# A change to a kernel

A Trainium2 kernel in raw Bass. Each change is traced through the code before it is run; then its result is given, and at the end why.

## The inputs

The reference program's inputs, by name, type and shape:

~~~text
L0_attn_x: float32 [8, 512, 128]
L0_attn_Wq: float32 [128, 128]
L0_attn_Wk: float32 [128, 128]
L0_attn_Wv: float32 [128, 128]
L0_attn_Wbeta: float32 [128, 4]
L0_attn_Wo: float32 [128, 128]
L0_attn_g_norm: float32 [32]
L0_ffn_ln1_g: float32 [128]
L0_ffn_ln1_b: float32 [128]
L0_ffn_ln2_g: float32 [128]
L0_ffn_ln2_b: float32 [128]
L0_ffn_wq: float32 [128, 128]
L0_ffn_bq: float32 [128]
L0_ffn_wk: float32 [128, 128]
L0_ffn_bk: float32 [128]
L0_ffn_wv: float32 [128, 128]
L0_ffn_bv: float32 [128]
L0_ffn_wo: float32 [128, 128]
L0_ffn_bo: float32 [128]
L0_ffn_gate_w: float32 [128, 8]
L0_ffn_gate_b: float32 [8]
L0_ffn_w1: float32 [8, 128, 512]
L0_ffn_b1: float32 [8, 512]
L0_ffn_w2: float32 [8, 512, 128]
L0_ffn_b2: float32 [8, 128]
L1_attn_w_qkv: float32 [128, 3072]
L1_attn_w_out: float32 [1024, 128]
L1_attn_b_out: float32 [128]
L1_attn_ln_gamma: float32 [128]
L1_attn_ln_beta: float32 [128]
L1_ffn_w_freq_real: float32 [128, 128]
L1_ffn_w_freq_imag: float32 [128, 128]
L1_ffn_bias: float32 [128]
~~~

## The kernel

This version passes the check below. Parts that the changes do not touch are left out, as marked.

~~~python
from contextlib import ExitStack
import numpy as np
import concourse.bass as bass
from concourse import mybir
F32 = mybir.dt.float32
F16 = mybir.dt.float16
ALU = mybir.AluOpType
ACT = mybir.ActivationFunctionType
AX = mybir.AxisListType.X
P = 128
B, N, D = 8, 512, 128
NT = N // P
T = B * NT
# ... lines 14 to 23 left out
def wait_ge(eng, sem, value, apart=None):
    eng.wait_ge(sem, value)
    if apart is not None:
        eng.sem_inc(apart, 1)
# ... lines 28 to 30 left out
    def __init__(self, sem, per, credit=0, unit=1):
        self.sem, self.per, self.credit, self.unit = sem, per, credit, unit
    def made(self, it, k):
        return (it * self.per + (k + 1 + self.credit)) * self.unit
# ... lines 35 to 39 left out
        self.eng, self.sem, self.per, self.it, self.n = eng, sem, per, it, 0
    def did(self, ins):
        ins.then_inc(self.sem, 1)
        self.n += 1
    def settle(self, apart=None):
        wait_ge(self.eng, self.sem, self.it * self.per + self.n, apart)
    def close(self):
        assert self.n == self.per, (self.n, self.per)
def bc(ap, n):
    return ap.unsqueeze(len(ap.shape)).broadcast_to([*ap.shape, n])
HA, DA = 4, 32
CH = N // DA
LB = DA // 2
LN_EPS = 1e-5
RMS_EPS = 1e-5
NORM_GROUPS = ((0, 1), (1, 4), (4, B))
def over_chunks(mask):
    return mask[:, :].unsqueeze(1).broadcast_to([P, CH, DA])
def delta_front(nc, g, ins, scratch):
    with ExitStack() as ctx:
        sb = lambda name, shape: ctx.enter_context(nc.sbuf_tensor(name, shape, F32))
        sem = phase_semaphores(nc, ctx, "_a")
        pb = lambda name, *shape: ctx.enter_context(nc.psum_tensor(name + "_ps_a", [P, *shape], F32))
# ... lines 63 to 65 left out
        stats, mv = sb("stats_a", [P, T, 6]), sb("mv_a", [P, T, 2])
        var_eps, rstd, shift = sb("var_eps_a", [P, T]), sb("rstd_a", [P, T]), sb("shift_a", [P, T])
# ... lines 68 to 74 left out
        own, w_loaded, w_ready, built, zeroed = sem("own"), sem("w_a_loaded"), sem("w_ready"), sem("built"), sem("zeroed")
        eye, inv_ready = sem("inv_eye"), [sem(f"inv_ready{i}") for i in range(2)]
        x_loaded = [sem(f"x_loaded{b}") for b in range(B)]
        made = lambda name, per=1: Product(sem(name), per)
        moments, rstd_ready, shift_ready, xn_ready = made("moments"), made("rstd_ready"), made("shift_ready"), made("xn_ready", NT)
# ... lines 80 to 86 left out
        group_of = lambda b: [n for n, (first, end) in enumerate(NORM_GROUPS) if first <= b < end][0]
# ... lines 88 to 166 left out
            def did(ins_):
                ins_.then_inc(own, 1)
                mine[0] += 1
            def settle():
                dve.wait_ge(own, mine[0])
            def take_moments(n):
                first, end = NORM_GROUPS[n]
                for b in range(first, end):
                    dve.wait_ge(x_loaded[b], 16)
                    for k in range(b * NT, (b + 1) * NT):
                        did(dve.bn_stats(stats[:, k, :], g.x[:, k, :]))
                settle()
                for k in range(first * NT, end * NT):
                    did(dve.bn_aggr(mv[:, k, :], stats[:, k, :]))
                settle()
                tiles = slice(first * NT, end * NT)
                dve.tensor_scalar(var_eps[:, tiles], mv[:, tiles, 1], LN_EPS, None, ALU.add).then_inc(moments.sem, 1)
            def centre(n):
                tiles = slice(NORM_GROUPS[n][0] * NT, NORM_GROUPS[n][1] * NT)
                dve.wait_ge(rstd_ready.sem, rstd_ready.made(n, 0))
                dve.scalar_tensor_tensor(out=shift[:, tiles], in0=mv[:, tiles, 0], scalar=-1.0, in1=rstd[:, tiles],
                                         op0=ALU.mult, op1=ALU.mult).then_inc(shift_ready.sem, 1)
# ... lines 189 to 216 left out
            def normalise(b):
                k, q = g.rhs[:, b, :, DA:2 * DA], raw[:, b % 2, 0, :, :]
                dve.wait_ge(inv_norm_ready.sem, inv_norm_ready.made(b, 0))
                dve.tensor_tensor(k, raw[:, b % 2, 1, :, :], bc(inv_norm[:, b % 2, 1, :], DA), ALU.mult).then_inc(normed.sem, 1)
                dve.tensor_tensor(q, q, bc(inv_norm[:, b % 2, 0, :], DA), ALU.mult).then_inc(normed.sem, 1)
                dve.wait_ge(normed.sem, normed.made(b, 0))
                did(dve.transpose(g.kqT[:, b, :, 0, :], k))
                dve.wait_ge(normed.sem, normed.made(b, 1))
                settle()
                dve.transpose(g.kqT[:, b, :, 1, :], q).then_inc(kqT_ready.sem, 1)
# ... lines 227 to 281 left out
            def centre(b):
                act.wait_ge(shift_ready.sem, shift_ready.made(group_of(b), 0))
                if b >= 2:
                    act.wait_ge(xT_ps.sem, xT_ps.made(b - 2, 0))
                for k in range(NT):
                    tile = b * NT + k
                    act.activation(xn[:, b % 2, k, :], g.x[:, tile, :], ACT.Identity, bias=shift[:, tile:tile + 1],
                                   scale=rstd[:, tile:tile + 1]).then_inc(xn_ready.sem, 1)
# ... lines 290 to 384 left out
def delta_solve(nc, g, scratch):
    with ExitStack() as ctx:
        sb = lambda name, shape: ctx.enter_context(nc.sbuf_tensor(name, shape, F32))
        sem = phase_semaphores(nc, ctx, "_s")
        pb = lambda name: ctx.enter_context(nc.psum_tensor(name + "_ps_s", [P, 4, N], F32))
        y_bank, z_bank = pb("y"), pb("z")
        y, z, w = sb("y_s", [P, 2, CH, 2 * DA]), sb("z_s", [P, 2, CH, 2 * DA]), sb("w_s", [P, 2, CH, DA])
        weighted, cross, rhs = sb("weighted", [P, 2, CH, DA]), sb("cross_s", [P, 2, CH, DA]), sb("rhs_s", [P, 2, CH, 2 * DA])
        made = lambda name, per=1: Product(sem(name), per)
# ... lines 394 to 397 left out
        HC = CH // 2
# ... lines 399 to 477 left out
def delta_scan(nc, g):
    with ExitStack() as ctx:
        sb = lambda name, shape: ctx.enter_context(nc.sbuf_tensor(name, shape, F32))
        sem = phase_semaphores(nc, ctx, "_r")
        pb = lambda name: ctx.enter_context(nc.psum_tensor(name + "_ps_r", [P, B, DA], F32))
# ... lines 483 to 485 left out
        made = lambda name, per=1: Product(sem(name), per)
# ... lines 487 to 545 left out
def delta_out(nc, g, ins):
    with ExitStack() as ctx:
        sb = lambda name, shape: ctx.enter_context(nc.sbuf_tensor(name, shape, F32))
        sem = phase_semaphores(nc, ctx, "_o")
        out_bank = [ctx.enter_context(nc.psum_tensor(f"out{i}_ps_o", [P, NT, D], F32)) for i in range(2)]
# ... lines 551 to 553 left out
        w_loaded, wo_ready, own = sem("wo_a_loaded"), sem("wo_a_ready"), sem("own")
        made = lambda name, per=1: Product(sem(name), per)
# ... lines 556 to 580 left out
            def did(ins_):
                ins_.then_inc(own, 1)
                mine[0] += 1
                dve.wait_ge(own, mine[0])
# ... lines 585 to 590 left out
            def normalise(b):
                dve.wait_ge(inv_rms_ready.sem, inv_rms_ready.made(b, 0))
                did(dve.tensor_tensor(on[:, b % 2, :, :], o(b), bc(inv_rms[:, b % 2, :], DA), ALU.mult))
                if b >= 2:
                    dve.wait_ge(out_ps.sem, out_ps.made(b - 2, 0))
                dve.transpose(oT[:, b % 2, :, :], on[:, b % 2, :, :]).then_inc(oT_ready.sem, 1)
# ... lines 597 to 624 left out
        self.scale = float(width) ** -0.5
        assert len(pairs) * width <= SHIFT_ROW and HG * HEAD_ROWS == P and width <= HEAD_ROWS
HG = 4
HEAD_ROWS = P // HG
SHIFT_ROW = 96
RING = 4
EXP_LAG, PV_LAG, OUT_LAG = 2, 3, 4
TILES = HG * NT
L0_ATT = Attention("l0", 16, 8, ((0, 0), (0, 1), (0, 2), (1, 0), (1, 1), (2, 0)))
L1_ATT = Attention("l1", 32, 32, ((0, 0), (0, 1), (1, 0)))
def attention(nc, g, a, scratch, w_out, out, addend):
    W, M, U = a.width, a.total, a.groups
    with ExitStack() as ctx:
        sb = lambda name, shape, dt=F32: ctx.enter_context(nc.sbuf_tensor(f"{name}_{a.name}", shape, dt))
        sem = phase_semaphores(nc, ctx, "_" + a.name)
        pb = lambda name: ctx.enter_context(nc.psum_tensor(f"{name}_{a.name}", [P, N], F32))
        max_ps, exp_ps = [pb(f"max{i}") for i in range(2)], [pb(f"exp{i}") for i in range(3)]
        pv_bank, sums_bank, y_bank = pb("pv_bank"), pb("sums_bank"), pb("y_bank")
# ... lines 643 to 646 left out
        ones = sb("ones", [P, HEAD_ROWS])
        maxima = sb("maxima", [P, 2, NT, HG])
        shift = sb("shift", [TILES, 2, P], F16)
# ... lines 650 to 656 left out
        made = lambda name, per=1: Product(sem(name), per)
        max_tile = made("max_tile", TILES)
        max_taken = made("max_taken", TILES)
        maxT_ps, shift_ready = made("maxT_ps"), made("shift_ready")
# ... lines 661 to 715 left out
        def _(pool):
# ... lines 717 to 719 left out
            pool.affine_select(out=rows, in_=rows, compare_op=ALU.not_equal, fill=1.0, base=0,
                               pattern=[[0, RING], [-1, HG], [0, N]], channel_multiplier=1).then_inc(cleared, 1)
# ... lines 722 to 736 left out
        def _(dve):
# ... lines 738 to 743 left out
            def step(turn, s):
                n = turn * U + s
                for at in range(TILES):
# ... lines 747 to 765 left out
                    if at == TILES - 1 and s == OUT_LAG - 1 and exists(turn, s, OUT_LAG):
                        dve.wait_ge(y_ps.sem, y_ps.made(n - OUT_LAG, 0))
                        tiles = bass.ds((turn - 1) * NT, NT)
# ... lines 769 to 772 left out
        def _(act):
            def step(turn, s):
                n = turn * U + s
                for at in range(TILES):
                    if exists(turn, s, EXP_LAG):
# ... lines 778 to 781 left out
                        act.activation(probs[:, i, at // NT, at % NT, :], exp_ps[exp_bank(s, at)][:, :], ACT.Exp,
                                       scale=a.scale).then_inc(prob_tile.sem, 1)
# ... lines 784 to 791 left out
                    if at == 4 and exists(turn, s, 1):
                        act.wait_ge(maxT_ps.sem, maxT_ps.made(n - 1, 0))
                        act.activation(shift[:, (s - 1) % 2, :], sums_bank[0:TILES, 0:P], ACT.Copy,
                                       scale=-1.0).then_inc(shift_ready.sem, 1)
            stream(act, step)
        @block.tensor
        def _(pe):
            pe.wait_ge(cleared, 2)
            def step(turn, s):
                n = turn * U + s
                for at in range(TILES):
# ... lines 803 to 812 left out
                    if exists(turn, s, EXP_LAG):
# ... lines 814 to 816 left out
                        before = [t for t in range(at) if exp_bank(s, t) == exp_bank(s, at)]
                        if before:
                            pe.wait_ge(prob_tile.sem, prob_tile.made(m, before[-1]))
                        elif exists(turn, s, EXP_LAG + 1):
                            before = [t for t in range(TILES) if exp_bank(s - 1, t) == exp_bank(s, at)]
# ... lines 822 to 877 left out
HALVES = 2
# ... lines 879 to 883 left out
def attention_l0(nc, g, scratch):
    a = L0_ATT
    W, M, U, HH = a.width, a.total, a.groups, HG // HALVES
    assert U == RING and L0_ROWS < PAIR_ROWS and OUT_LAG <= U
    with ExitStack() as ctx:
        sb = lambda name, shape, dt=F32: ctx.enter_context(nc.sbuf_tensor(name + "_l0", shape, dt))
        sem = phase_semaphores(nc, ctx, "_l0")
        pb = lambda name, *shape: ctx.enter_context(nc.psum_tensor(name + "_l0", [P, *shape], F32))
# ... lines 892 to 896 left out
        maxima, shift = sb("maxima", [P, 2, HALVES, NT, HH]), sb("shift", [TILES, 2, P], F16)
# ... lines 898 to 903 left out
        made = lambda name, per=1: Product(sem(name), per)
        max_pair, max_taken = made("max_pair", L0_PAIRS), made("max_taken", L0_PAIRS)
        maxT_ps, shift_ready = made("maxT_ps"), made("shift_ready")
# ... lines 907 to 966 left out
        def _(pool):
            pool.memset(picks[:, :, :], 0.0).then_inc(picks_built, 1)
            pool.wait_ge(picks_built, 1)
            pool.affine_select(out=picks[:, :, :], in_=picks[:, :, :], compare_op=ALU.not_equal, fill=1.0, base=0,
                               pattern=[[-1, HH], [0, N]], channel_multiplier=1).then_inc(picks_built, 1)
        @block.vector
        def _(dve):
            dve.memset(pv_bank[:, :], 0.0).then_inc(cleared, 1)
            def step(turn, s):
                n = turn * U + s
                for p in range(L0_PAIRS):
# ... lines 978 to 991 left out
                    if p == 0 and closes_batch(turn, s, OUT_LAG + 2):
                        dve.wait_ge(y_ps.sem, turn - 1)
                        tiles = bass.ds((turn - 2) * NT, NT)
# ... lines 995 to 998 left out
        def _(act):
            def step(turn, s):
                n = turn * U + s
                for p in range(L0_PAIRS):
                    hh, k = p // NT, p % NT
                    for half in range(HALVES):
                        at = HALVES * p + half
                        if exists(turn, s, EXP_LAG):
# ... lines 1007 to 1010 left out
                            act.activation(probs[:, i, HALVES * hh + half, k, :], exp_ps[half][:, :], ACT.Exp,
                                           scale=a.scale).then_inc(prob_tile.sem, 1)
                        if at == 6 and exists(turn, s, 1):
                            act.wait_ge(maxT_ps.sem, maxT_ps.made(n - 1, 0))
                            act.activation(shift[:, (s - 1) % 2, :], misc[0:TILES, 0:P], ACT.Copy,
                                           scale=-1.0).then_inc(shift_ready.sem, 1)
# ... lines 1017 to 1105 left out
def prep_l0(nc, g, ins, scratch):
    a = L0_ATT
    with ExitStack() as ctx:
        sb = lambda name, shape, dt=F32: ctx.enter_context(nc.sbuf_tensor(name + "_c", shape, dt))
        sem = phase_semaphores(nc, ctx, "_c")
        pb = lambda name: ctx.enter_context(nc.psum_tensor(name + "_ps_c", [P, N], F32))
        znT_bank, qk_bank, v_bank = pb("znT"), [pb("q"), pb("k")], pb("v")
        w = sb("w", [P, 3, D])
        col = sb("col", [P, 4])
        bv = sb("bv", [P, D])
        stats, mv, var_eps, rstd = sb("stats", [P, NT, 6]), sb("mv", [P, NT, 2]), sb("var_eps", [P, 2, NT]), sb("rstd", [P, 2, NT])
        zn, hT = sb("zn", [P, NT, D]), sb("hT", [P, N])
# ... lines 1118 to 1123 left out
        own, own_z, w_loaded = sem("own"), sem("own_z"), sem("w_loaded")
        made = lambda name, per=1, credit=0, unit=1: Product(sem(name), per, credit, unit)
        moments, rstd_ready = made("moments", 2), made("rstd_ready", 2)
        zn_ready, znT_ps, hT_ready = made("zn_ready", NT), made("znT_ps", 1), made("hT_ready", 1)
# ... lines 1128 to 1161 left out
        def _(pool):
            pool.memset(v[:, :, :, :, a.width:L0_V], 1.0).then_inc(ones_built, 1)
            pool.wait_ge(w_loaded, 16 * 9)
            with pool.Fori(0, B) as b:
                for i in range(2):
                    pool.wait_ge(moments.sem, moments.made(b, i))
                    pool.tensor_tensor(rstd[:, i, :], var_eps[:, i, :], g.minus_half[:, 0:NT], ALU.pow).then_inc(rstd_ready.sem, 1)
                for k in range(NT):
                    pool.wait_ge(zn_ready.sem, zn_ready.made(b, k))
# ... lines 1171 to 1173 left out
        def _(dve):
            dve.wait_ge(w_loaded, 16 * 9)
            dve.sem_inc(v_ready.sem, NT)
            def moments_of(rows, me, i):
                for k in range(NT):
                    me.did(dve.bn_stats(stats[:, k, :], rows(k)))
                me.settle(g.passed)
                for k in range(NT):
                    me.did(dve.bn_aggr(mv[:, k, :], stats[:, k, :]))
                me.settle()
                dve.tensor_scalar(var_eps[:, i, :], mv[:, :, 1], LN_EPS, None, ALU.add).then_inc(moments.sem, 1)
# ... lines 1185 to 1187 left out
            def normalise_x(b):
                me = Own(dve, own_z, 3 * NT, b)
                dve.wait_ge(rstd_ready.sem, rstd_ready.made(b, 0))
                for k in range(NT):
                    me.did(dve.tensor_scalar(g.z[:, b * NT + k, :], g.x[:, b * NT + k, :], mv[:, k, 0:1], rstd[:, 0, k:k + 1],
                                             ALU.subtract, ALU.mult))
                me.settle(g.passed)
                moments_of(lambda k: g.z[:, b * NT + k, :], me, 1)
            def normalise_z(b, first=False):
                dve.wait_ge(rstd_ready.sem, rstd_ready.made(b, 1))
                if not first:
                    dve.wait_ge(znT_ps.sem, znT_ps.made(b - 1, 0))
                for k in range(NT):
                    dve.tensor_scalar(zn[:, k, :], g.z[:, b * NT + k, :], mv[:, k, 0:1], rstd[:, 1, k:k + 1],
                                      ALU.subtract, ALU.mult).then_inc(zn_ready.sem, 1)
            def step(b, i, ahead):
                dve.wait_ge(znT_ps.sem, znT_ps.made(b, 0))
                dve.tensor_scalar(hT[:, :], znT_bank[:, :], col[:, 0:1], col[:, 1:2], ALU.mult, ALU.add).then_inc(hT_ready.sem, 1)
                if ahead:
                    normalise_x(b + 1)
                for s in range(2):
                    dve.wait_ge(qk_ps.sem, qk_ps.made(b, s))
                    dve.tensor_scalar(qk[:, s, :], qk_bank[s][:, :], col[:, 2 + s:3 + s], None, ALU.add).then_inc(qk_sb.sem, 1)
# ... lines 1211 to 1219 left out
                dve.tensor_tensor(qk[:, :, :], qk[:, :, :], parts[:, i, :, 0, :], ALU.subtract).then_inc(rest.sem, 1)
# ... lines 1221 to 1223 left out
                dve.tensor_tensor(parts[:, i, :, 2, :], qk[:, :, :], parts[:, i, :, 1, :], ALU.subtract).then_inc(part2.sem, 1)
            moments_of_x(0)
            normalise_x(0)
            normalise_z(0, first=True)
# ... lines 1228 to 1244 left out
        def _(pe):
            pe.wait_ge(w_loaded, 16 * 9)
            def transposes(b):
                for k in range(NT):
                    pe.wait_ge(zn_ready.sem, zn_ready.made(b, k))
                    ins = pe.transpose(znT_bank[:, k * P:(k + 1) * P], zn[:, k, :], g.ident[:, :])
                ins.then_inc(znT_ps.sem, 1)
            def projections(b):
                pe.wait_ge(hT_ready.sem, hT_ready.made(b, 0))
                for s in range(2):
                    pe.matmul(qk_bank[s][:, :], w[:, s, :], hT[:, :], start=True, stop=True).then_inc(qk_ps.sem, 1)
                pe.wait_ge(v_ready.sem, v_ready.made_before(b, NT - 1))
                for k in range(NT):
                    ins = pe.matmul(v_bank[:, k * D:(k + 1) * D], hT[:, k * P:(k + 1) * P], w[:, 2, :], start=True, stop=True)
# ... lines 1259 to 1264 left out
E_, F_ = 8, 512
FT = F_ // P
ROUTES = T + E_
# ... lines 1268 to 1270 left out
def moe(nc, g, ins, scratch):
    I32, U32 = mybir.dt.int32, mybir.dt.uint32
    with ExitStack() as ctx:
        sb = lambda name, shape, dt=F32: ctx.enter_context(nc.sbuf_tensor(name + "_e", shape, dt))
        sem = phase_semaphores(nc, ctx, "_e")
# ... lines 1276 to 1296 stand in the diff
        table, tails = sb("table", [P, 2, ROUTES], I32), sb("tails", [P, E_], I32)
        got = sb("got", [P, SLOTS, ROW])
        oneT, mid = sb("oneT", [P, 2, P]), sb("mid", [P, 2, F_])
        midT, y = sb("midT", [P, 2, FT, P]), sb("y", [P, DEPTH, D])
        back = sb("back", [P, 2, NT, D])
# ... lines 1302 to 1308 stand in the diff
        tail_ready = sem("tail_ready")
        got_in = [sem(f"got_in{s}") for s in range(SLOTS)]
        oneT_ps, oneT_sb, mid_ps, mid_sb = made("oneT_ps"), made("oneT_sb"), made("mid_ps"), made("mid_sb")
        midT_ps, midT_sb, y_ps, y_sb = made("midT_ps"), made("midT_sb"), made("y_ps"), made("y_sb")
        y_out = [sem(f"y_out{s}") for s in range(DEPTH)]
        back_in, added = [sem(f"back_in{s}") for s in range(2)], made("added")
        def fill_tails(eng, experts):
            eng.wait_ge(tail_ready, 1)
# ... lines 1317 to 1322 stand in the diff
            sp.dma_start(gate_w[:, :], ins["L0_ffn_gate_w"]).then_inc(w_loaded, 16)
            sp.dma_start(gate_b[:, :], ins["L0_ffn_gate_b"].partition_broadcast(P)).then_inc(w_loaded, 16)
            for n, name in enumerate(("ln2_g", "ln2_b")):
                sp.dma_start(col[:, n:n + 1], ins["L0_ffn_" + name].rearrange("(p a) -> p a", a=1)).then_inc(w_loaded, 16)
            sp.dma_start(w1[:, :, :], ins["L0_ffn_w1"].rearrange("e p f -> p e f")).then_inc(experts_in, 16)
# ... lines 1328 to 1336 left out
            sp.wait_ge(scattered, 16 * T)
# ... lines 1338 to 1353 left out
        def _(pool):
            pool.iota(rows[:, :, D:ROW].bitcast(I32).rearrange("p k o -> p (k o)"), pattern=[[P, T]], base=0,
                      channel_multiplier=1).then_inc(ids_ready, 1)
            pool.memset(zeros[:, :, :], 0.0).then_inc(zeros_ready, 1)
            pool.wait_ge(zeros_ready, 1)
            pool.iota(zeros[:, :, D:ROW].bitcast(I32).rearrange("p k o -> p (k o)"), pattern=[[P, 2 * E_]], base=B * N,
                      channel_multiplier=1).then_inc(zeros_ready, 1)
            pool.memset(ones[:, :], 1.0).then_inc(built, 1)
            pool.memset(upto[:, :, :], 1.0).then_inc(built, 1)
            pool.wait_ge(built, 2)
            pool.affine_select(out=below[:, :], in_=ones[:, :], compare_op=ALU.is_gt, fill=0.0, base=0, pattern=[[1, P]],
                               channel_multiplier=-1).then_inc(built, 1)
# ... lines 1366 to 1388 stand in the diff
            for i in range(ROUTES):
                pool.wait_ge(y_sb.sem, y_sb.made(i, 0))
                pool.wait_ge(got_in[i % SLOTS], 16 * (i // SLOTS + 1))
                ids = got[:, i % SLOTS, D:ROW].bitcast(U32)
                pool.indirect_dma_start(out=scratch.by_token[:, :], out_offset=bass.IndirectOffsetOnAxis(ids, 0),
                                        in_=y[:, i % DEPTH, :], in_offset=None).then_inc(y_out[i % DEPTH], 16)
        @block.vector
        def _(dve):
            mine = [0]
            def did(ins_):
                ins_.then_inc(own, 1)
# ... lines 1400 to 1429 stand in the diff
                did(dve.tensor_tensor(logits[:, :, :], logits[:, :, :], bc(best[:, :], E_), ALU.is_equal))
                settle()
                did(dve.tensor_tensor(logits[:, :, :], logits[:, :, :], pref[:, :, :], ALU.mult))
# ... lines 1433 to 1460 stand in the diff
                settle()
                did(dve.tensor_reduce(tiles[:, :], over[:, :, :], AX, ALU.add))
                settle()
                did(dve.tensor_tensor(part[:, :, :], tiles[:, :].unsqueeze(1).broadcast_to([P, E_, E_]), upto[:, :, :], ALU.mult))
# ... lines 1465 to 1467 left out
                did(dve.tensor_tensor(past[:, :, :], bc(routes[:, :], E_), ends[:, :].unsqueeze(1).broadcast_to([P, ROUTES, E_]), ALU.is_ge))
# ... lines 1469 to 1471 left out
                did(dve.tensor_tensor(past[:, :, :], past[:, :, :], tiles[:, :].unsqueeze(1).broadcast_to([P, ROUTES, E_]), ALU.mult))
                settle()
                did(dve.tensor_reduce(first[:, :], past[:, :, :], AX, ALU.add))
                settle()
                did(dve.tensor_tensor(first[:, :], routes[:, :], first[:, :], ALU.subtract))
                did(dve.tensor_scalar(table[:, 1, :], owner[:, :], float(E_ - 1), None, ALU.min))
                settle()
                did(dve.tensor_scalar(first[:, :], first[:, :], float(P), None, ALU.mult))
                settle()
                did(dve.scalar_tensor_tensor(out=table[:, 0, :], in0=owner[:, :], scalar=float(REGION), in1=first[:, :],
                                             op0=ALU.mult, op1=ALU.add))
# ... lines 1483 to 1503 stand in the diff
            def lay_out(i):
                dve.wait_ge(oneT_ps.sem, oneT_ps.made(i, 0))
                if i >= 2:
                    dve.wait_ge(mid_ps.sem, mid_ps.made(i - 2, 0))
                dve.tensor_scalar(oneT[:, i % 2, :], zT_bank[i % 2][:, 0:P], col[:, 0:1], col[:, 1:2], ALU.mult,
                                  ALU.add).then_inc(oneT_sb.sem, 1)
            lay_out(0)
            for i in range(ROUTES + 3):
                if i + 1 < ROUTES:
                    lay_out(i + 1)
                if i < ROUTES:
# ... lines 1515 to 1518 left out
                    dve.tensor_tensor(mid[:, i % 2, :].unsqueeze(1), mid_bank[i % 2][:, :].unsqueeze(1), b1[:, bass.ds(expert[i], 1), :],
                                      ALU.add).then_inc(mid_sb.sem, 1)
                if i >= 3:
# ... lines 1522 to 1525 left out
                    dve.tensor_tensor(y[:, n % DEPTH, :].unsqueeze(1), y_bank[n % 2][:, 0:D].unsqueeze(1), b2[:, bass.ds(expert.pop(n), 1), :],
                                      ALU.add).then_inc(y_sb.sem, 1)
            for b in range(B):
                at = slice(b * NT, (b + 1) * NT)
                dve.wait_ge(summed.sem, summed.made(b, 0))
                dve.wait_ge(back_in[b % 2], 16 * (b // 2 + 1))
# ... lines 1532 to 1537 stand in the diff
                act.wait_ge(midT_ps.sem, midT_ps.made(i, 0))
                if i >= 2:
                    act.wait_ge(y_ps.sem, y_ps.made(i - 2, 0))
                act.activation(midT[:, i % 2, :, :].rearrange("p f t -> p (f t)"), midT_bank[i % 2][:, :], ACT.Relu).then_inc(midT_sb.sem, 1)
        @block.tensor
        def _(pe):
            pe.wait_ge(w_loaded, 16 * 4)
            pe.wait_ge(built, 8)
            def transposes(b):
                if b >= 2:
                    pe.wait_ge(hT_ready.sem, hT_ready.made(b - 2, 0))
                for k in range(NT):
                    pe.wait_ge(zn_ready.sem, zn_ready.made(b, k))
                    last = pe.transpose(zT_bank[b % 2][:, k * P:(k + 1) * P], rows[:, b * NT + k, 0:D], g.ident[:, :])
# ... lines 1552 to 1577 stand in the diff
                pe.wait_ge(got_in[i % SLOTS], 16 * (i // SLOTS + 1))
                if i >= 2:
                    pe.wait_ge(oneT_sb.sem, oneT_sb.made(i - 2, 0))
                pe.transpose(zT_bank[i % 2][:, 0:P], got[:, i % SLOTS, 0:D], g.ident[:, :]).then_inc(oneT_ps.sem, 1)
            expert = {}
            def first_product(i):
# ... lines 1584 to 1586 left out
                pe.matmul(mid_bank[i % 2][:, :].unsqueeze(1), oneT[:, i % 2, :], w1[:, bass.ds(expert[i], 1), :], start=True,
# ... lines 1588 to 1592 left out
            def mid_transposes(i):
# ... lines 1594 to 1596 left out
                for f in range(FT):
                    last = pe.transpose(midT_bank[i % 2][:, f * P:(f + 1) * P], mid[:, i % 2, f * P:(f + 1) * P], g.ident[:, :])
                last.then_inc(midT_ps.sem, 1)
            def second_product(i):
# ... lines 1601 to 1604 left out
                for f in range(FT):
                    last = pe.matmul(y_bank[i % 2][:, 0:D].unsqueeze(1), midT[:, i % 2, f, :], w2[:, bass.ds(e, 1), f, :],
                                     start=(f == 0), stop=(f == FT - 1))
                last.then_inc(y_ps.sem, 1)
# ... lines 1609 to 1622 left out
def prep_l1(nc, g, ins, scratch):
    a = L1_ATT
    with ExitStack() as ctx:
        sb = lambda name, shape, dt=F32: ctx.enter_context(nc.sbuf_tensor(name + "_g", shape, dt))
        sem = phase_semaphores(nc, ctx, "_g")
        pb = lambda name: ctx.enter_context(nc.psum_tensor(name + "_ps_g", [P, N], F32))
        xnT_bank, bank = pb("xnT"), [pb(f"ring{i}") for i in range(4)]
        w = sb("w", [P, 3 * a.heads * a.width])
        stats, mv, var_eps, rstd = sb("stats", [P, NT, 6]), sb("mv", [P, NT, 2]), sb("var_eps", [P, NT]), sb("rstd", [P, NT])
# ... lines 1632 to 1635 left out
        own, w_loaded, out_loaded = sem("own"), sem("w_loaded"), sem("out_loaded")
        made = lambda name, per=1, credit=0, unit=1: Product(sem(name), per, credit, unit)
        moments, rstd_ready, zn_ready = made("moments"), made("rstd_ready"), made("xn_ready", NT, NT)
# ... lines 1639 to 1645 left out
        def _(sp):
            sp.dma_start(w[:, :], ins["L1_attn_w_qkv"]).then_inc(w_loaded, 16)
# ... lines 1648 to 1668 left out
        def _(pool):
            with pool.Fori(0, B) as b:
                pool.wait_ge(moments.sem, moments.made(b, 0))
                pool.tensor_tensor(rstd[:, :], var_eps[:, :], g.minus_half[:, 0:NT], ALU.pow).then_inc(rstd_ready.sem, 1)
        @block.vector
        def _(dve):
            dve.sem_inc(part1.sem, QK_TILES)
            def normalise(b, it):
                me = Own(dve, own, 2 * NT, it)
                for k in range(NT):
                    me.did(dve.bn_stats(stats[:, k, :], g.x[:, b * NT + k, :]))
                me.settle(g.passed)
                for k in range(NT):
                    me.did(dve.bn_aggr(mv[:, k, :], stats[:, k, :]))
                me.settle()
                dve.tensor_scalar(var_eps[:, :], mv[:, :, 1], LN_EPS, None, ALU.add).then_inc(moments.sem, 1)
                dve.wait_ge(rstd_ready.sem, rstd_ready.made(it, 0))
                dve.wait_ge(xnT_ps.sem, xnT_ps.made_before(it, 0))
                for k in range(NT):
                    dve.tensor_scalar(xn[:, k, :], g.x[:, b * NT + k, :], mv[:, k, 0:1], rstd[:, k:k + 1],
                                      ALU.subtract, ALU.mult).then_inc(zn_ready.sem, 1)
            with dve.Fori(0, B) as b:
                normalise(b, b)
                for i in range(QK_TILES):
                    dve.wait_ge(part0.sem, part0.made(b, i))
                    dve.tensor_tensor(parts[:, i, 1, :], bank[i % 4][:, :], parts[:, i, 0, :], ALU.subtract).then_inc(part1.sem, 1)
        @block.scalar
        def _(act):
            act.sem_inc(v_sb.sem, v_cols)
            with act.Fori(0, B) as b:
                act.wait_ge(xnT_ps.sem, xnT_ps.made(b, 0))
                act.copy(xnT[:, 0, :], xnT_bank[:, :]).then_inc(xnT_sb.sem, 1)
                for i in range(QK_TILES):
                    act.wait_ge(tile_ps.sem, tile_ps.made(b, i))
                    act.wait_ge(parts_stored[i].sem, parts_stored[i].made_before(b, 0))
                    act.copy(parts[:, i, 0, :], bank[i % 4][:, :]).then_inc(part0.sem, 1)
# ... lines 1705 to 1737 left out
def post_l1(nc, g, ins, out):
    with ExitStack() as ctx:
        sb = lambda name, shape, dt=F32: ctx.enter_context(nc.sbuf_tensor(name + "_h", shape, dt))
        sem = phase_semaphores(nc, ctx, "_h")
        pb = lambda name: ctx.enter_context(nc.psum_tensor(name + "_ps_h", [P, N], F32))
        xnT_bank, f_bank, filter_bank = [pb(f"xnT{s}") for s in range(2)], [pb(f"f{s}") for s in range(2)], pb("filter")
        rows = sb("rows", [P, 3, D])
        fourier, wf, filt, half = sb("fourier", [P, 3, D]), sb("wf", [P, 2, D]), sb("filter", [P, D]), sb("half", [P, 2, D])
        stats, mv = sb("stats", [P, 2, 2, NT, 6]), sb("mv", [P, 2, 2, NT, 2])
        var_eps, rstd, shift = sb("var_eps", [P, 2, 2, NT]), sb("rstd", [P, 2, 2, NT]), sb("shift", [P, 2, 2, NT])
        xn, xnT, res = sb("xn", [P, 2, NT, D]), sb("xnT", [P, 2, N]), sb("res", [P, 2, NT, D])
        own, rows_loaded, w_loaded = sem("own"), sem("rows_loaded"), sem("w_loaded")
        half_ps, half_sb, filt_ps, filt_sb = sem("half_ps"), sem("half_sb"), sem("filt_ps"), sem("filt_sb")
        made = lambda name, per=1: Product(sem(name), per)
        moments, rstd_ready, shift_ready = [[made(f"{n}{i}") for i in range(2)] for n in ("moments", "rstd_ready", "shift_ready")]
# ... lines 1753 to 1773 left out
        def _(pool):
            def reciprocal_std(i, b):
                pool.wait_ge(moments[i].sem, moments[i].made(b, 0))
                pool.tensor_tensor(rstd[:, i, b % 2, :], var_eps[:, i, b % 2, :], g.minus_half[:, 0:NT], ALU.pow).then_inc(rstd_ready[i].sem, 1)
# ... lines 1778 to 1793 left out
        def _(dve):
            mine = [0]
            def did(ins_):
                ins_.then_inc(own, 1)
                mine[0] += 1
            def settle():
                dve.wait_ge(own, mine[0])
# ... lines 1801 to 1808 left out
            def centre(i, b):
                dve.wait_ge(rstd_ready[i].sem, rstd_ready[i].made(b, 0))
                dve.scalar_tensor_tensor(out=shift[:, i, b % 2, :], in0=mv[:, i, b % 2, :, 0], scalar=-1.0, in1=rstd[:, i, b % 2, :],
                                         op0=ALU.mult, op1=ALU.mult).then_inc(shift_ready[i].sem, 1)
# ... lines 1813 to 1844 left out
        def _(act):
            def scaled(i, b, k):
                return dict(bias=shift[:, i, b % 2, k:k + 1], scale=rstd[:, i, b % 2, k:k + 1])
            for t in range(1, B + 3):
                if t <= B:
                    b = t - 1
                    act.wait_ge(shift_ready[0].sem, shift_ready[0].made(b, 0))
                    for k in range(NT):
                        last = act.activation(g.y[:, b * NT + k, :], g.y[:, b * NT + k, :], ACT.Identity, **scaled(0, b, k))
# ... lines 1854 to 1866 left out
        def _(pe):
# ... lines 1868 to 1877 left out
            for b in range(B):
                if b >= 2:
                    pe.wait_ge(xnT_sb.sem, xnT_sb.made(b - 2, 0))
                for k in range(NT):
                    pe.wait_ge(xn_ready.sem, xn_ready.made(b, k))
                    last = pe.transpose(xnT_bank[b % 2][:, k * P:(k + 1) * P], xn[:, b % 2, k, :], g.ident[:, :])
# ... lines 1884 to 1887 left out
                for k in range(NT):
                    last = pe.matmul(f_bank[b % 2][:, k * D:(k + 1) * D], xnT[:, b % 2, k * P:(k + 1) * P], filt[:, :], start=True, stop=True)
# ... lines 1890 to 1893 left out
        sb = lambda name, shape: ctx.enter_context(nc.sbuf_tensor(name, shape, F32))
# ... lines 1895 to 1897 left out
        g.minus_half = sb("minus_half", [P, 64])
# ... lines 1899 to 1956 left out
~~~

## The check

Each version is built for the chip and then run in the instruction-level simulator with its race detector on. The run must end, and the outputs must be finite and agree with the reference within bounds. A version can fail by a data race, a semaphore race, a deadlock, NaN or inf, wrong values, a read of memory that it has not written, or a refusal by the build. The simulator fills memory that was never written with NaN and refuses most reads of bytes that still belong to an earlier tile. The race detector takes semaphore waits and drains, with what follows from them, as order. Queue order serves between TensorE's matmuls and transposes, except in the row-tile case below; on another engine it does not order a compute instruction's write after an earlier compute instruction's read, whatever the distance. It also counts as data races, when nothing orders them, two engines on one PSUM bank and 32-partition quadrant, reads included; two matmuls from different row tiles of one tiling mode into one bank and quadrant; and two Pool instructions in which different Q7 cores both read or both write the same 16 partitions, the cores being counted from each operand's start partition. A wait on an engine's compute instruction covers its earlier compute instructions. Most reads of SBUF or PSUM bytes last written under another tensor's name are refused, padding included.

## Change 1, to the kernel above

~~~diff
--- before.py
+++ after.py
@@ -1276,21 +1276,20 @@
         pb = lambda name: ctx.enter_context(nc.psum_tensor(name + "_ps_e", [P, N], F32))
         zT_bank, mid_bank = [pb(f"zT{i}") for i in range(2)], [pb(f"mid{i}") for i in range(2)]
         midT_bank, y_bank = [pb(f"midT{i}") for i in range(2)], [pb(f"y{i}") for i in range(2)]
-        logits_bank, rank_bank = y_bank
         w1, w2 = sb("w1", [P, E_, F_]), sb("w2", [P, E_, FT, D])
         b1, b2 = sb("b1", [P, E_, F_]), sb("b2", [P, E_, D])
         gate_w, gate_b, col = sb("gate_w", [P, E_]), sb("gate_b", [P, E_]), sb("col", [P, 2])
         rows = sb("rows", [P, T, ROW])
         zeros = sb("zeros", [P, 2 * E_, ROW])
         below, ones = sb("below", [P, P]), sb("ones", [P, P])
-        pref, region, upto = sb("pref", [P, NT, E_]), sb("region", [P, E_]), sb("upto", [P, E_, E_])
+        pref, region, upto = sb("pref", [P, 2 * NT, E_]), sb("region", [P, E_]), sb("upto", [P, E_, E_])
         steps, routes = sb("steps", [P, T]), sb("routes", [P, ROUTES])
-        stats, mv = sb("stats", [P, 2, NT, 6]), sb("mv", [P, 2, NT, 2])
-        var_eps, rstd = sb("var_eps", [P, 2, NT]), sb("rstd", [P, 2, NT])
+        stats, mv = sb("stats", [P, T, 6]), sb("mv", [P, T, 2])
+        var_eps, rstd, shift = sb("var_eps", [P, T]), sb("rstd", [P, T]), sb("shift", [P, T])
         hT = sb("hT", [P, 2, N])
-        logits, best = sb("logits", [P, NT, E_]), sb("best", [P, NT])
+        logits, best = sb("logits", [P, 2 * NT, E_]), sb("best", [P, 2 * NT])
         choice, before = sb("choice", [P, T, E_]), sb("before", [P, T + 1, E_])
-        place, placed, dest = sb("place", [P, NT, E_]), sb("placed", [P, NT]), sb("dest", [P, T], U32)
+        place, placed, dest = sb("place", [P, 2 * NT, E_]), sb("placed", [P, 2 * NT]), sb("dest", [P, T], U32)
         count, tiles, ends = sb("count", [P, E_]), sb("tiles", [P, E_]), sb("ends", [P, E_])
         over, part = sb("over", [P, E_, T]), sb("part", [P, E_, E_])
         past, owner, first = sb("past", [P, ROUTES, E_]), sb("owner", [P, ROUTES]), sb("first", [P, ROUTES])
@@ -1302,7 +1301,7 @@
         own, w_loaded, experts_in, zeroed = sem("own"), sem("w_loaded"), sem("experts_in"), sem("zeroed")
         built, ids_ready, zeros_ready = sem("built"), sem("ids_ready"), sem("zeros_ready")
         made = lambda name, per=1: Product(sem(name), per)
-        moments, rstd_ready, zn_ready = made("moments"), made("rstd_ready"), made("zn_ready", NT)
+        moments, rstd_ready, shift_ready, zn_ready = made("moments"), made("rstd_ready"), made("shift_ready"), made("zn_ready", NT)
         zT_ps, hT_ready, logits_ps, chosen = made("zT_ps"), made("hT_ready"), made("logits_ps"), made("chosen")
         rank_ps, dest_ready, summed = made("rank_ps"), made("dest_ready"), made("summed")
         counted, table_ready, scattered = sem("counted"), sem("table_ready"), sem("scattered")
@@ -1317,6 +1316,12 @@
             for e in experts:
                 at = eng.value_load(tails[0:1, e:e + 1], min_val=e * REGION, max_val=e * REGION + B * N)
                 eng.dma_start(scratch.sorted[bass.ds(at, P), :], zeros[:, e, :]).then_inc(zeroed, 16)
+        group_of = lambda b: [n for n, (first, end) in enumerate(NORM_GROUPS) if first <= b < end][0]
+        tiles_of = lambda n: slice(NORM_GROUPS[n][0] * NT, NORM_GROUPS[n][1] * NT)
+        PAIRS = B // 2
+        of_pair = lambda p: slice(p * 2 * NT, (p + 1) * 2 * NT)
+        logits_bank, rank_bank, count_bank = [*mid_bank, *midT_bank], y_bank, zT_bank[0]
+        by_tile = lambda bank: bank[:, 0:2 * NT * E_].rearrange("p (k e) -> p k e", e=E_)
         block = ctx.enter_context(nc.Block())
         @block.sync
         def _(sp):
@@ -1366,23 +1371,21 @@
             pool.affine_select(out=upto[:, :, :], in_=upto[:, :, :], compare_op=ALU.is_ge, fill=0.0, base=0,
                                pattern=[[1, E_], [-1, E_]], channel_multiplier=0).then_inc(built, 1)
             exact = dict(allow_small_or_imprecise_dtypes=True, channel_multiplier=0)
-            pool.iota(pref[:, :, :], pattern=[[0, NT], [-1, E_]], base=E_, **exact).then_inc(built, 1)
+            pool.iota(pref[:, :, :], pattern=[[0, 2 * NT], [-1, E_]], base=E_, **exact).then_inc(built, 1)
             pool.iota(region[:, :], pattern=[[REGION, E_]], base=0, **exact).then_inc(built, 1)
             pool.iota(steps[:, :], pattern=[[P, T]], base=0, **exact).then_inc(built, 1)
             pool.iota(routes[:, :], pattern=[[1, ROUTES]], base=0, **exact).then_inc(built, 1)
-            def reciprocal_std(b):
-                pool.wait_ge(moments.sem, moments.made(b, 0))
-                pool.tensor_tensor(rstd[:, b % 2, :], var_eps[:, b % 2, :], g.minus_half[:, 0:NT], ALU.pow).then_inc(rstd_ready.sem, 1)
-            def scatter(b):
-                pool.wait_ge(dest_ready.sem, dest_ready.made(b, 0))
-                for k in range(b * NT, (b + 1) * NT):
+            def scatter(p):
+                pool.wait_ge(dest_ready.sem, dest_ready.made(p, 0))
+                for k in range(of_pair(p).start, of_pair(p).stop):
                     pool.indirect_dma_start(out=scratch.sorted[:, :], out_offset=bass.IndirectOffsetOnAxis(dest[:, k:k + 1], 0),
                                             in_=rows[:, k, :], in_offset=None).then_inc(scattered, 16)
-            for i in range(B + 2):
-                if i < B:
-                    reciprocal_std(i)
-                if i >= 2:
-                    scatter(i - 2)
+            for n in range(len(NORM_GROUPS)):
+                pool.wait_ge(moments.sem, moments.made(n, 0))
+                size = tiles_of(n).stop - tiles_of(n).start
+                pool.tensor_tensor(rstd[:, tiles_of(n)], var_eps[:, tiles_of(n)], g.minus_half[:, 0:size], ALU.pow).then_inc(rstd_ready.sem, 1)
+            for p in range(PAIRS):
+                scatter(p)
             for b in range(B):
                 pool.tensor_tensor(g.x[:, b * NT:(b + 1) * NT, :], g.x[:, b * NT:(b + 1) * NT, :], g.z[:, b * NT:(b + 1) * NT, :],
                                    ALU.add).then_inc(summed.sem, 1)
@@ -1400,30 +1403,24 @@
                 mine[0] += 1
             def settle():
                 dve.wait_ge(own, mine[0])
-            z = lambda b, k: g.z[:, b * NT + k, :]
-            def take_moments(b):
-                if b >= 2:
-                    dve.wait_ge(rstd_ready.sem, rstd_ready.made(b - 2, 0))
-                for k in range(NT):
-                    did(dve.bn_stats(stats[:, b % 2, k, :], z(b, k)))
-                settle()
-                for k in range(NT):
-                    did(dve.bn_aggr(mv[:, b % 2, k, :], stats[:, b % 2, k, :]))
-                settle()
-                dve.tensor_scalar(var_eps[:, b % 2, :], mv[:, b % 2, :, 1], LN_EPS, None, ALU.add).then_inc(moments.sem, 1)
-            def normalise(b):
-                dve.wait_ge(rstd_ready.sem, rstd_ready.made(b, 0))
-                for k in range(NT):
-                    dve.tensor_scalar(rows[:, b * NT + k, 0:D], z(b, k), mv[:, b % 2, k, 0:1], rstd[:, b % 2, k:k + 1],
-                                      ALU.subtract, ALU.mult).then_inc(zn_ready.sem, 1)
-            def affine(b):
-                dve.wait_ge(zT_ps.sem, zT_ps.made(b, 0))
-                dve.tensor_scalar(hT[:, b % 2, :], zT_bank[b % 2][:, :], col[:, 0:1], col[:, 1:2], ALU.mult, ALU.add).then_inc(hT_ready.sem, 1)
-            def choose(b):
-                at = slice(b * NT, (b + 1) * NT)
-                dve.wait_ge(logits_ps.sem, logits_ps.made(b, 0))
-                did(dve.tensor_tensor(logits[:, :, :], logits_bank[:, 0:NT * E_].rearrange("p (k e) -> p k e", k=NT),
-                                      gate_b[:, :].unsqueeze(1).broadcast_to([P, NT, E_]), ALU.add))
+            def take_moments(n):
+                tiles = tiles_of(n)
+                for k in range(tiles.start, tiles.stop):
+                    did(dve.bn_stats(stats[:, k, :], g.z[:, k, :]))
+                settle()
+                for k in range(tiles.start, tiles.stop):
+                    did(dve.bn_aggr(mv[:, k, :], stats[:, k, :]))
+                settle()
+                dve.tensor_scalar(var_eps[:, tiles], mv[:, tiles, 1], LN_EPS, None, ALU.add).then_inc(moments.sem, 1)
+            def centre(n):
+                tiles = tiles_of(n)
+                dve.wait_ge(rstd_ready.sem, rstd_ready.made(n, 0))
+                dve.scalar_tensor_tensor(out=shift[:, tiles], in0=mv[:, tiles, 0], scalar=-1.0, in1=rstd[:, tiles],
+                                         op0=ALU.mult, op1=ALU.mult).then_inc(shift_ready.sem, 1)
+            def choose(p):
+                dve.wait_ge(logits_ps.sem, logits_ps.made(2 * p + 1, 0))
+                did(dve.tensor_tensor(logits[:, :, :], by_tile(logits_bank[p]),
+                                      gate_b[:, :].unsqueeze(1).broadcast_to([P, 2 * NT, E_]), ALU.add))
                 settle()
                 did(dve.tensor_reduce(best[:, :], logits[:, :, :], AX, ALU.max))
                 settle()
@@ -1433,28 +1430,27 @@
                 settle()
                 did(dve.tensor_reduce(best[:, :], logits[:, :, :], AX, ALU.max))
                 settle()
-                did(dve.tensor_tensor(choice[:, at, :], logits[:, :, :], bc(best[:, :], E_), ALU.is_equal))
-                settle()
-                for k in range(b * NT, (b + 1) * NT):
+                did(dve.tensor_tensor(choice[:, of_pair(p), :], logits[:, :, :], bc(best[:, :], E_), ALU.is_equal))
+                settle()
+                for k in range(of_pair(p).start, of_pair(p).stop):
                     last = dve.tensor_tensor(before[:, k + 1, :], before[:, k, :], choice[:, k, :], ALU.add)
-                    if k + 1 < (b + 1) * NT:
+                    if k + 1 < of_pair(p).stop:
                         did(last)
                         settle()
                 last.then_inc(chosen.sem, 1)
-            def destine(b):
-                at = slice(b * NT, (b + 1) * NT)
-                dve.wait_ge(rank_ps.sem, rank_ps.made(b, 0))
-                did(dve.tensor_tensor(place[:, :, :], rank_bank[:, 0:NT * E_].rearrange("p (k e) -> p k e", k=NT),
-                                      region[:, :].unsqueeze(1).broadcast_to([P, NT, E_]), ALU.add))
-                settle()
-                did(dve.tensor_tensor(place[:, :, :], place[:, :, :], choice[:, at, :], ALU.mult))
+            def destine(p):
+                dve.wait_ge(rank_ps.sem, rank_ps.made(p, 0))
+                did(dve.tensor_tensor(place[:, :, :], by_tile(rank_bank[p % 2]),
+                                      region[:, :].unsqueeze(1).broadcast_to([P, 2 * NT, E_]), ALU.add))
+                settle()
+                did(dve.tensor_tensor(place[:, :, :], place[:, :, :], choice[:, of_pair(p), :], ALU.mult))
                 settle()
                 did(dve.tensor_reduce(placed[:, :], place[:, :, :], AX, ALU.add))
                 settle()
-                dve.tensor_copy(dest[:, at], placed[:, :]).then_inc(dest_ready.sem, 1)
+                dve.tensor_copy(dest[:, of_pair(p)], placed[:, :]).then_inc(dest_ready.sem, 1)
             def tabulate():
                 dve.wait_ge(counted, 1)
-                did(dve.tensor_copy(count[:, :], logits_bank[:, 0:E_]))
+                did(dve.tensor_copy(count[:, :], count_bank[:, 0:E_]))
                 settle()
                 dve.tensor_tensor(tails[:, :], count[:, :], region[:, :], ALU.add).then_inc(tail_ready, 1)
                 did(dve.tensor_tensor(over[:, :, :], bc(count[:, :], T), steps[:, :].unsqueeze(1).broadcast_to([P, E_, T]), ALU.is_gt))
@@ -1483,21 +1479,17 @@
                 settle()
                 dve.sem_inc(table_ready, 1)
             did(dve.memset(before[:, 0, :], 0.0))
+            take_moments(0)
+            take_moments(1)
+            centre(0)
+            take_moments(2)
+            centre(1)
+            centre(2)
             dve.wait_ge(w_loaded, 16 * 4)
             dve.wait_ge(built, 8)
-            dve.wait_ge(ids_ready, 1)
-            settle()
-            for i in range(B + 2):
-                if i < B:
-                    take_moments(i)
-                if 1 <= i <= B:
-                    affine(i - 1)
-                if i >= 2:
-                    destine(i - 2)
-                if i < B:
-                    normalise(i)
-                if 1 <= i <= B:
-                    choose(i - 1)
+            for p in range(PAIRS):
+                choose(p)
+                destine(p)
             tabulate()
             dve.wait_ge(experts_in, 64)
             expert = {}
@@ -1532,6 +1524,23 @@
                 dve.tensor_tensor(g.x[:, at, :], g.x[:, at, :], back[:, b % 2, :, :], ALU.add).then_inc(added.sem, 1)
         @block.scalar
         def _(act):
+            def normalise(b):
+                act.wait_ge(shift_ready.sem, shift_ready.made(group_of(b), 0))
+                for k in range(b * NT, (b + 1) * NT):
+                    act.activation(rows[:, k, 0:D], g.z[:, k, :], ACT.Identity, bias=shift[:, k:k + 1],
+                                   scale=rstd[:, k:k + 1]).then_inc(zn_ready.sem, 1)
+            def affine(b):
+                act.wait_ge(zT_ps.sem, zT_ps.made(b, 0))
+                if b >= 2:
+                    act.wait_ge(logits_ps.sem, logits_ps.made(b - 2, 0))
+                act.activation(hT[:, b % 2, :], zT_bank[b % 2][:, :], ACT.Identity, bias=col[:, 1:2], scale=col[:, 0:1]).then_inc(hT_ready.sem, 1)
+            act.wait_ge(ids_ready, 1)
+            act.wait_ge(w_loaded, 16 * 4)
+            normalise(0)
+            for b in range(B):
+                if b + 1 < B:
+                    normalise(b + 1)
+                affine(b)
             act.wait_ge(zeros_ready, 2)
             fill_tails(act, range(E_ // 2, E_))
             for i in range(ROUTES):
@@ -1552,26 +1561,25 @@
                 last.then_inc(zT_ps.sem, 1)
             def score(b):
                 pe.wait_ge(hT_ready.sem, hT_ready.made(b, 0))
-                if b:
-                    pe.wait_ge(chosen.sem, chosen.made(b - 1, 0))
-                for k in range(NT):
-                    last = pe.matmul(logits_bank[:, k * E_:(k + 1) * E_], hT[:, b % 2, k * P:(k + 1) * P], gate_w[:, :], start=True, stop=True)
+                for k in range(NT):
+                    at = (b % 2 * NT + k) * E_
+                    last = pe.matmul(logits_bank[b // 2][:, at:at + E_], hT[:, b % 2, k * P:(k + 1) * P], gate_w[:, :], start=True, stop=True)
                 last.then_inc(logits_ps.sem, 1)
-            def rank(b):
-                at = slice(b * NT, (b + 1) * NT)
-                pe.wait_ge(chosen.sem, chosen.made(b, 0))
-                if b:
-                    pe.wait_ge(dest_ready.sem, dest_ready.made(b - 1, 0))
-                pe.matmul(rank_bank[:, 0:NT * E_], below[:, :], choice[:, at, :], start=True, stop=False)
-                pe.matmul(rank_bank[:, 0:NT * E_], ones[:, :], before[:, at, :], start=False, stop=True).then_inc(rank_ps.sem, 1)
-            for i in range(B + 1):
-                if i >= 1:
-                    score(i - 1)
-                if i < B:
-                    transposes(i)
-                if i >= 1:
-                    rank(i - 1)
-            pe.matmul(logits_bank[:, 0:E_], ones[:, :], before[:, T, :], start=True, stop=True).then_inc(counted, 1)
+            def rank(p):
+                pe.wait_ge(chosen.sem, chosen.made(p, 0))
+                if p >= 2:
+                    pe.wait_ge(dest_ready.sem, dest_ready.made(p - 2, 0))
+                pe.matmul(rank_bank[p % 2][:, 0:2 * NT * E_], below[:, :], choice[:, of_pair(p), :], start=True, stop=False)
+                pe.matmul(rank_bank[p % 2][:, 0:2 * NT * E_], ones[:, :], before[:, of_pair(p), :], start=False, stop=True).then_inc(rank_ps.sem, 1)
+            transposes(0)
+            for b in range(B):
+                if b + 1 < B:
+                    transposes(b + 1)
+                score(b)
+                if b >= 2 and b % 2 == 0:
+                    rank(b // 2 - 1)
+            rank(PAIRS - 1)
+            pe.matmul(count_bank[:, 0:E_], ones[:, :], before[:, T, :], start=True, stop=True).then_inc(counted, 1)
             pe.wait_ge(experts_in, 64)
             pe.wait_ge(table_ready, 1)
             def one_transpose(i):
~~~

### Trace

1. Hunks in order.
- The alias `logits_bank, rank_bank = y_bank` is removed.
- `pref`, `logits`, `best`, `place`, `placed` grow to 2·NT = 8 tiles. `stats`, `mv`, `var_eps`, `rstd` become T = 32 wide. `shift` [P, 32] is new.
- New semaphore `shift_ready`, per 1.
- New helpers. `logits_bank` = mid0, mid1, midT0, midT1; `rank_bank` = y0, y1; `count_bank` = zT0.
- Pool: iota over 8 tiles, `rstd` per group, scatter per pair.
- DVE: moments and `centre` per group, `choose` per pair; `normalise` and `affine` leave.
- DVE: `destine` per pair, `tabulate` reads zT0.
- DVE main order changes; the `ids_ready` wait and one `settle()` go.
- ScalarE receives `normalise` and `affine`.
- PE: `score`, `rank` and the count matmul move to the new banks.

2. Space. SBUF grows by under 2 KiB per partition: `stats` 192 to 768 B, `mv` 64 to 256 B, `var_eps` and `rstd` 32 to 128 B each, `shift` 128 B, the other small tiles doubled. The total cannot be formed. PSUM keeps its eight banks.

3. Group statistics. Groups cover tiles 0:4, 4:16, 16:32. `moments`, `rstd_ready` and `shift_ready` each reach 1, 2, 3. Sizes 4, 12, 16 fit `minus_half` [P, 64]. Every column is written once, so no overwrite question arises. Does `centre(n)` read `mv` safely? The `settle()` after `bn_aggr` precedes it, and `rstd` arrives through `rstd_ready.made(n, 0)` = n+1. The memset of `before[:, 0, :]` lost its own `settle()`, but it is a `did`, and the first `settle()` in `take_moments(0)` counts it. The local name `tiles` shadows the buffer only inside those two functions.

4. ScalarE `normalise(b)`. `group_of` gives 0 for b=0, 1 for b=1..3, 2 for b=4..7, so the waits are 1, 2, 3. `shift_ready` follows DVE's wait on `rstd_ready`, which orders the `rstd` read as well. The arithmetic is z·rstd − mean·rstd, equal to the old form up to rounding. `zn_ready` gains 4 per batch, matching per NT. Does the read of `g.z` meet a writer? Pool's `g.x + g.z` only reads it. `act.wait_ge(ids_ready, 1)` carries the id columns along ACT, PE, DVE, `dest_ready` to the scatter.

5. `affine(b)`. Identity with `scale=col[:, 0:1]`, `bias=col[:, 1:2]` gives x·g + b, from PSUM to SBUF, legal for ScalarE; `w_loaded` 64 covers `col`. Is `hT[:, b % 2]` overwritten while `score(b-2)` reads it? For b=2 the wait is `logits_ps` ≥ 1, for b=7 it is ≥ 6: closed. Is `zT_bank[b % 2]` rewritten under the read? `transposes(b)` waits `hT_ready.made(b - 2, 0)`. While PE writes zT[(b+1)%2], ScalarE reads the other bank.

6. Progress. PE runs T0, T1, S0, T2, S1, T3, S2, R0, T4, S3, T5, S4, R1, T6, S5, T7, S6, R2, S7, R3. ScalarE runs N0, N1, A0, N2, A1, and so on to N7, A6, A7. A2 needs T2 and S0, both earlier than S2. T3 needs A1 and N3; N3 follows A1. R0 needs `choose(0)`, which needs `logits_ps` ≥ 2 from S1, already issued. R2 needs `destine(0)`, which needs R0, and `choose(2)`, which needs S5 and, by DVE order, `destine(1)` after R1. R3 needs S7 and `destine(2)` after R2. DVE's three `centre` calls depend only on Pool's first loop, which precedes the scatters. No cycle forms.

7. Logits banks. Batches 2p and 2p+1 write columns 0:32 and 32:64 of bank p, each matmul `start=True, stop=True`. The Trainium skill, PSUM — Partial Sum Buffer, states that a first matmul clears written-bits over the bank but not data, so earlier columns survive. `choose(p)` waits 2p+2 (2, 4, 6, 8) and reads all 64 written columns. The removed `chosen` wait in `score` is unneeded, since each pair owns a bank. Later reuse of mid and midT banks follows `pe.wait_ge(table_ready, 1)`, raised after DVE's final `settle()`.

8. Rank banks. `rank(p)` writes 64 columns of y[p%2] as one group of two matmuls. For p=2 it waits `dest_ready` ≥ 1, for p=3 ≥ 2, each following the PSUM read of `destine(p-2)`. `before[:, of_pair(p), :]` covers indices 8p..8p+7 and `chosen` fires on the write of 8p+8, after settled earlier writes.

9. DVE neighbours. The last add of `choose(p)` writes `before[:, 8p+8]` and increments `chosen`, not `own`. The next pair reads it. In between, `destine(p)` waits `rank_ps`, which PE raised after waiting `chosen.made(p, 0)`, so the write is ordered; the settles on later instructions cover it too. The closing `tensor_copy(dest, placed)` is no `did`. Can the next `tensor_reduce(placed…)` overwrite under that read? `choose(p+1)` runs several `did` and `settle()` pairs in between, and a wait on an instruction covers the engine's earlier ones. `place` is last read by a settled reduce. `best` and `logits` are rewritten after settles.

10. Count bank. The count matmul writes zT0 columns 0:8. The last ScalarE read of zT0 is A6; S6 waited `hT_ready` ≥ 7 and S7 ≥ 8, so PE is past it. It reads `before[:, 32, :]`, covered by R3's wait `chosen` ≥ 4. `tabulate` reads after `counted` ≥ 1 and copies only written columns. Does `one_transpose(0)` overwrite zT0 under that copy? It follows `table_ready`, raised after the copy settled. `one_transpose(1)` writes zT1, last read by A7, which S7 waited for. `lay_out` reads on DVE follow `oneT_ps`, after all ScalarE reads.

11. Scatters. Four pairs of eight give 32 DMAs, total 512, equal to `16 * T`. `rows[:, k, 0:D]` is ordered through `zn_ready`, the transposes, `score`, `choose`, `rank` and `dest_ready`. Token order is unchanged: rank is earlier rows in the tile plus totals of earlier tiles. `built` still reaches 8: two memsets, two selects, four iotas.

12. Later y-bank use. The first `second_product` writes y0 after `table_ready`, which follows `destine(3)` and its settles. ScalarE's `fill_tails` now comes after A7 and waits `tail_ready`; nothing before `tabulate` depends on it. SP's lines 1328 to 1353 are partly left out; no semaphore they could name changes its total except `chosen`, `rank_ps` and `dest_ready`, now 4 each, and the printed SP wait uses `scattered`.

13. Weighing. No race, cycle or unwritten read follows from the printed lines. The riskiest new access is the count matmul into zT0, a bank ScalarE reads and PE later reuses; `pe.wait_ge(hT_ready.sem, hT_ready.made(b, 0))` closes the earlier side and `pe.wait_ge(table_ready, 1)` the later. A small numerical risk remains, since altered rounding in the normalisation could flip a near-tied expert choice. The forecast is a pass.

Verdict before the run: it passes the check (chance of passing: 85 in 100).

### Result

The version passed the check. It also gave the right result on a Trainium2 chip.

## Why change 1 passed

A near version failed with a data race:

~~~text
PsumBankConflict: PSUM bank conflict (core 0): PE WRITE(y0_ps_e) and the earlier DVE READ(y0_ps_e) both use PSUM bank 6, partitions 0-31, and nothing orders them: the earlier instruction is DVE instruction #1029 and engine PE is only synchronized with DVE instructions through #1027.
Prior Instruction I-7864 : DVE TensorTensor wait:S[logits_ps_e]>=2 out=[dt.float32@logits_e_set:[[64, 128], [1, 64]]] in=[dt.float32@y0_ps_e_set:[[512, 128], [1, 64]], dt.float32@gate_b_e_set:[[8, 128], [0, 8], [1, 8]]] op=AluOpType.add  update:S[own_e]++1
[cut]
~~~

From that version to this one (the hunks that bear on the fault; 3 others are left out):

~~~diff
--- before.py
+++ after.py
@@ -1277,5 +1277,4 @@
         zT_bank, mid_bank = [pb(f"zT{i}") for i in range(2)], [pb(f"mid{i}") for i in range(2)]
         midT_bank, y_bank = [pb(f"midT{i}") for i in range(2)], [pb(f"y{i}") for i in range(2)]
-        logits_bank, rank_bank = y_bank
         w1, w2 = sb("w1", [P, E_, F_]), sb("w2", [P, E_, FT, D])
         b1, b2 = sb("b1", [P, E_, F_]), sb("b2", [P, E_, D])
@@ -1322,5 +1321,6 @@
         PAIRS = B // 2
         of_pair = lambda p: slice(p * 2 * NT, (p + 1) * 2 * NT)
-        in_bank = lambda p: slice(p * 2 * NT * E_, (p + 1) * 2 * NT * E_)
+        logits_bank, rank_bank, count_bank = [*mid_bank, *midT_bank], y_bank, zT_bank[0]
+        by_tile = lambda bank: bank[:, 0:2 * NT * E_].rearrange("p (k e) -> p k e", e=E_)
         block = ctx.enter_context(nc.Block())
         @block.sync
@@ -1420,5 +1420,5 @@
             def choose(p):
                 dve.wait_ge(logits_ps.sem, logits_ps.made(2 * p + 1, 0))
-                did(dve.tensor_tensor(logits[:, :, :], logits_bank[:, in_bank(p)].rearrange("p (k e) -> p k e", e=E_),
+                did(dve.tensor_tensor(logits[:, :, :], by_tile(logits_bank[p]),
                                       gate_b[:, :].unsqueeze(1).broadcast_to([P, 2 * NT, E_]), ALU.add))
                 settle()
@@ -1563,11 +1563,13 @@
                 pe.wait_ge(hT_ready.sem, hT_ready.made(b, 0))
                 for k in range(NT):
-                    at = (b * NT + k) * E_
-                    last = pe.matmul(logits_bank[:, at:at + E_], hT[:, b % 2, k * P:(k + 1) * P], gate_w[:, :], start=True, stop=True)
+                    at = (b % 2 * NT + k) * E_
+                    last = pe.matmul(logits_bank[b // 2][:, at:at + E_], hT[:, b % 2, k * P:(k + 1) * P], gate_w[:, :], start=True, stop=True)
                 last.then_inc(logits_ps.sem, 1)
             def rank(p):
                 pe.wait_ge(chosen.sem, chosen.made(p, 0))
-                pe.matmul(rank_bank[:, in_bank(p)], below[:, :], choice[:, of_pair(p), :], start=True, stop=False)
-                pe.matmul(rank_bank[:, in_bank(p)], ones[:, :], before[:, of_pair(p), :], start=False, stop=True).then_inc(rank_ps.sem, 1)
+                if p >= 2:
+                    pe.wait_ge(dest_ready.sem, dest_ready.made(p - 2, 0))
+                pe.matmul(rank_bank[p % 2][:, 0:2 * NT * E_], below[:, :], choice[:, of_pair(p), :], start=True, stop=False)
+                pe.matmul(rank_bank[p % 2][:, 0:2 * NT * E_], ones[:, :], before[:, of_pair(p), :], start=False, stop=True).then_inc(rank_ps.sem, 1)
             transposes(0)
             for b in range(B):
~~~

The easiest place to break was PSUM bank sharing between PE and VectorE once `score` lost its `chosen` wait. The check counts two engines on one bank and quadrant as a race when nothing orders them, and the Trainium skill, PSUM — Partial Sum Buffer, states that different columns of one bank and quadrant still collide.

The near version kept all logits in one bank, `at = (b * NT + k) * E_`. The message names `choose(0)`'s add: `S[logits_ps_e]>=2`, reading 64 columns of `y0_ps_e`. The PE instruction is cut off; it is likely `score(2)`, writing columns 64:96 of that bank before `rank(0)` has waited on `chosen`. The columns are disjoint, yet bank 6 is the same.

Here `logits_bank[b // 2]` with `[*mid_bank, *midT_bank]` gives each of the four pairs its own bank, and `choose(p)` reads it only after both batches, at `logits_ps` 2, 4, 6, 8. In the original kernel `chosen.made(b - 1, 0)` protected the single bank.

The rank banks alternate through `rank_bank[p % 2]`, with `dest_ready.made(p - 2, 0)` waiting for the last reader; `chosen.made(p, 0)` already covers that read, since `destine(p - 2)` comes earlier on VectorE. The count goes to `zT_bank[0]`, last read by `affine(6)`, which `score(6)` waited for.

The trace in hindsight. The forecast was right. Step 7 decided it: each pair owns a logits bank, so the dropped `chosen` wait costs nothing. Steps 8 and 10 closed the rank and count banks. One remark in step 12 is false, without consequence: `chosen`, `rank_ps` and `dest_ready` are not the only semaphores whose totals change, since `moments` and `rstd_ready` fall from 8 to 3 and the total of `own` changes too. Step 7 argued from one bank per pair without stating the bank-and-quadrant rule that the near version broke. Step 12's y-bank reuse after `table_ready` rests partly on left-out lines, as does step 12's remark on SP's waits. The pass settles those doubts, and the concern in step 13 about a flipped expert choice, for the tested inputs.

To carry over. When a wait between a PE writer and a VectorE reader of PSUM is dropped to deepen a pipeline, check that in-flight stages use different banks, since disjoint columns of one bank and quadrant still conflict, and that each bank's reuse waits on its last reader.
